# Padding of the bucketed edge-row buffer: filling only each bucket's last tile and the tail of the buffer instead of all of it

A Trainium2 kernel in raw Bass, reviewed for correctness before it was run.

## The reference

~~~python
import numpy as np
import jax
import jax.numpy as jnp
def _softmax(x, axis=-1):
    return jax.nn.softmax(x, axis=axis)
def _gelu(x):
    return jax.nn.gelu(x, approximate=True)
def _silu(x):
    return jax.nn.silu(x)
def _sigmoid(x):
    return jax.nn.sigmoid(x)
def _layernorm(x, axis=-1, eps=1e-05):
    m = jnp.mean(x, axis=axis, keepdims=True)
    v = jnp.var(x, axis=axis, keepdims=True)
    return (x - m) / jnp.sqrt(v + eps)
def _scatter_add(tgt, idx, src, axis=0):
    return tgt.at[idx].add(src)
def _segment_sum(src, seg, n):
    return jax.ops.segment_sum(src, seg, n)
kernel_name = 'mk_gnn_preln_d1_gnn_r8_563013'
def setup_inputs(seed: int=0):
    np.random.seed(seed)
    _w = jnp.asarray
    def _rec_inputs():
        import jax
        import jax.numpy as jnp
        _gk = jax.random.key(seed)
        x = -0.000202 + 1 * jax.random.normal(jax.random.fold_in(_gk, 1), (12500, 128), jnp.float32)
        _s = jax.random.randint(jax.random.fold_in(_gk, 2), (200000,), 0, 12500, jnp.int32)
        _d = jax.random.randint(jax.random.fold_in(_gk, 3), (200000,), 0, 12500, jnp.int32)
        _loop = jnp.arange(12500, dtype=jnp.int32)
        src = jnp.concatenate([_s, _d, _loop])
        dst = jnp.concatenate([_d, _s, _loop])
        _o = jnp.argsort(dst, stable=True)
        src = src[_o]
        dst = dst[_o]
        edge_attr_64 = 0.000189758 + 1.00013 * jax.random.normal(jax.random.fold_in(_gk, 11), (412500, 64), jnp.float32)
        return (x, src, dst, edge_attr_64)
    x, src, dst, edge_attr_64 = _rec_inputs()
    def _L0_gnn_setup():
        import jax, jax.numpy as jnp
        import numpy as np
        N_NODES = 6250
        N_EDGES = 100000
        F_NODE = 128
        F_EDGE = 64
        MSG = 32
        key = jax.random.key(seed)
        k1, k2, k3, k4, k5, k6, k7 = jax.random.split(key, 7)
        node_features = jax.random.normal(k1, (N_NODES, F_NODE), dtype=jnp.float32)
        edge_node_indices = jax.random.randint(k2, (2, N_EDGES), 0, N_NODES, dtype=jnp.int64)
        edge_features = jax.random.normal(k3, (N_EDGES, F_EDGE), dtype=jnp.float32)
        edge_in = 2 * F_NODE + F_EDGE
        node_in = F_NODE + MSG
        W_edge = jax.random.uniform(k4, (edge_in, MSG), dtype=jnp.float32, minval=-1.0, maxval=1.0) / np.sqrt(edge_in)
        b_edge = jax.random.uniform(k5, (MSG,), dtype=jnp.float32, minval=-1.0, maxval=1.0) / np.sqrt(edge_in)
        W_node = jax.random.uniform(k6, (node_in, F_NODE), dtype=jnp.float32, minval=-1.0, maxval=1.0) / np.sqrt(node_in)
        b_node = jax.random.uniform(k7, (F_NODE,), dtype=jnp.float32, minval=-1.0, maxval=1.0) / np.sqrt(node_in)
        return {'node_features': node_features, 'edge_node_indices': edge_node_indices, 'edge_features': edge_features, 'W_edge': W_edge, 'b_edge': b_edge, 'W_node': W_node, 'b_node': b_node}
    _L0_gnn_all = _L0_gnn_setup()
    _L0_gnn_in = {k: v for k, v in _L0_gnn_all.items() if k in ('W_edge', 'b_edge', 'W_node', 'b_node')}
    del _L0_gnn_all
    return {'x': x, 'src': src, 'dst': dst, 'edge_attr_64': edge_attr_64, 'L0_gnn_W_edge': _L0_gnn_in['W_edge'], 'L0_gnn_b_edge': _L0_gnn_in['b_edge'], 'L0_gnn_W_node': _L0_gnn_in['W_node'], 'L0_gnn_b_node': _L0_gnn_in['b_node']}
def reference(x, src, dst, edge_attr_64, L0_gnn_W_edge, L0_gnn_b_edge, L0_gnn_W_node, L0_gnn_b_node):
    import jax
    import jax.numpy as jnp
    def _L0_gnn_ref(node_features, edge_node_indices, edge_features, W_edge, b_edge, W_node, b_node):
        import jax, jax.numpy as jnp
        import numpy as np
        N_NODES = 6250
        N_EDGES = 100000
        F_NODE = 128
        F_EDGE = 64
        MSG = 32
        node0 = edge_node_indices[0]
        node1 = edge_node_indices[1]
        message_input = jnp.concatenate([node_features[node0], node_features[node1], edge_features], axis=1)
        messages = jax.nn.relu(message_input @ W_edge + b_edge)
        msg_sums = jax.ops.segment_sum(messages, node0, num_segments=node_features.shape[0])
        node_input = jnp.concatenate([node_features, msg_sums], axis=1)
        return jax.nn.relu(node_input @ W_node + b_node)
    edge_index = jnp.stack([src, dst])
    h = jnp.maximum(_layernorm(x, axis=-1), 0.0)
    x = x + _L0_gnn_ref(h, edge_index, edge_attr_64, L0_gnn_W_edge, L0_gnn_b_edge, L0_gnn_W_node, L0_gnn_b_node)
    return x
_drawn_inputs = setup_inputs
def setup_inputs(seed=0):
    import zlib
    import numpy as np
    out = dict(_drawn_inputs(seed))
    spreads = {}
    factors = {'L0_gnn_b_node': 2.749}
    for name, (base, spread) in spreads.items():
        noise = np.random.default_rng([zlib.crc32(name.encode()), seed]).standard_normal(out[name].shape)
        drawn = base * np.exp(spread * noise) if base else spread * noise
        out[name] = jnp.asarray(drawn.astype(out[name].dtype))
    for name, factor in factors.items():
        out[name] = (out[name] * factor).astype(out[name].dtype)
    return out
~~~

## The kernel before

This version passed the check below.

Parts that the change does not touch are left out, as marked.

~~~python
import concourse.bass as bass
from concourse import mybir
from contextlib import ExitStack
def gnn_layer(nc, x, src, dst, ef, w_edge, b_edge, w_node, b_node, y):
    f32, bf16, i32 = mybir.dt.float32, mybir.dt.bfloat16, mybir.dt.int32
    ALU = mybir.AluOpType
    ACT = mybir.ActivationFunctionType
    AX = mybir.AxisListType.X
    ds = bass.ds
    P = 128
    N, F = x.shape
    E, FE = ef.shape
    M = w_edge.shape[1]
    J = 4
    T = P * J
    NS = -(-E // T)
    LAST0 = E - T
    SEEN = (NS * T - E) // J
    assert (NS * T - E) % J == 0 and NS % 2 == 0
    SB = -(-NS // P)
    assert SB % 2 == 1 and SB >= 3
    NB = -(-N // P)
    NTAIL = N - (NB - 1) * P
    NS2 = -(-(E // T + NB + 1) // 12) * 12
    assert NS2 * T >= E + NB * (T - 1)
    ROWS = NS2 * T
    RW = M + 1
    SPARE = NB
    DG = 8
    DU = NB // DG + 1
    GC = 8
    DV = DU + DG
    assert DU * GC <= P and DU * DG > NB and DU * DG <= P
    CB = 14
    NC = NB // CB
    assert NC * CB == NB
    WC = F + 2 * M
    FG = 4
    NG = -(-NB // FG)
    rows = nc.dram_tensor("edge_rows", (ROWS, RW), f32, kind="Internal").ap()
    b_parts = nc.dram_tensor("b_parts", ((NB + 1) * P, 3 * M), bf16, kind="Internal").ap()
    b_rows = nc.dram_tensor("b_rows", (NB * P, M), f32, kind="Internal").ap()
    bucket_dram = nc.dram_tensor("bucket_of", (1, P * 8), i32, kind="Internal").ap()
    ctx = ExitStack()
    with ctx:
        def sb(name, shape, dt, where=ctx):
            return where.enter_context(nc.sbuf_tensor(name, shape, dt))
        def sem(name):
            return ctx.enter_context(nc.semaphore(name))
        psum = ctx.enter_context(nc.psum_tensor("psum", [P, 8, 512], f32))
        psumb = psum[:, :, :].bitcast(bf16)
        ident = sb("ident", [P, P], bf16)
        identf = sb("identf", [P, P], f32)
        ones = sb("ones", [P, P], bf16)
        onesf = sb("onesf", [P, P], f32)
        upper = sb("upper", [P, P], bf16)
        iota_i = sb("iota_i", [P, P], i32)
        part_i = sb("part_i", [P, 1], i32)
        sidx_i = sb("sidx_i", [P, 8], i32)
        iota = sb("iota", [P, P], bf16)
        iotaf = sb("iotaf", [P, P], f32)
        partf = sb("partf", [P, 1], f32)
        sidx = sb("sidx", [P, 8], f32)
        eps = sb("eps", [P, 1], f32)
        FILL = ROWS * RW // P // 96
        filler = sb("filler", [P, FILL], f32)
        assert 96 * P * FILL == ROWS * RW
        wcat = sb("wcat", [P, WC], f32)
        bias = sb("bias", [P, WC], f32)
        w_ef = sb("w_ef", [P, 2 * M], f32)
        w_sum = sb("w_sum", [P, FG, F], f32)
        hi_col = sb("hi_col", [P, SB * P, J], bf16)
        lo_col = sb("lo_col", [P, SB * P, J], bf16)
        dst_col = sb("dst_col", [P, SB * P, J], i32)
        rel_row = sb("rel_row", [P, SB, T], bf16)
        base = sb("base", [P, NB], f32)
        match = sb("match", [P, 1], f32)
        general_i = sb("general_i", [P, 1], i32)
        bucket_row = sb("bucket_row", [1, P * 8], i32)
        a_tab = sb("a_tab", [P, NB + 1, 3, M], bf16)
        ypart = sb("ypart", [P, NB, F], f32)
        consts, cast = sem("consts"), sem("cast")
        weights_in, idx_in, idx_clear = sem("weights_in"), sem("idx_in"), sem("idx_clear")
        w_clear = sem("w_clear")
        filled = sem("filled")
        dve_e, cols_t, cols_out = sem("dve_e"), sem("cols_t"), sem("cols_out")
        idx_rows, viol_ready, counted, buckets_ready = sem("idx_rows"), sem("viol_ready"), sem("counted"), sem("buckets_ready")
        dcols_out, count_mm, flag_mm = sem("dcols_out"), sem("count_mm"), sem("flag_mm")
        low_steps, digits_ready, digits_mm = sem("low_steps"), sem("digits_ready"), sem("digits_mm")
        bucket_out, bucket_in = sem("bucket_out"), sem("bucket_in")
        with ExitStack() as tmp:
            src_row = sb("src_row", [P, SB, T], i32, tmp)
            dst_row = sb("dst_row", [P, SB, T], i32, tmp)
            t1 = sb("t1", [P, SB, T], i32, tmp)
            t2 = sb("t2", [P, SB, T], i32, tmp)
            hi_row = sb("hi_row", [P, SB, T], bf16, tmp)
            lo_row = sb("lo_row", [P, SB, T], bf16, tmp)
            spans = sb("spans", [P, 4, SB], f32, tmp)
            viol = sb("viol", [P, 1], f32, tmp)
            violb = sb("violb", [P, 1], bf16, tmp)
            low = sb("low", [P, T], bf16, tmp)
            digits = ypart[:, :, :].bitcast(bf16).rearrange("p b f -> p (b f)")[:, 0:2 * DV * T]\
                .rearrange("p (k g v c) -> p k g v c", k=2, v=DV, c=GC)
            digit_i = sb("digit_i", [P, 4, P], i32, tmp)
            digit_f = sb("digit_f", [P, 4, P], f32, tmp)
            same_col = sb("same_col", [P, P], f32, tmp)
            upper_is = sb("upper_is", [P, P], f32, tmp)
            upper_next = sb("upper_next", [P, P], f32, tmp)
            pairs = sb("pairs", [P, DG * GC], f32, tmp)
            pair_sum = sb("pair_sum", [P, DG], f32, tmp)
            spread_sum = sb("spread_sum", [P, DU, DG], f32, tmp)
            c_f = sb("c_f", [P, 3, NB], f32, tmp)
            c_i = sb("c_i", [P, 2, NB], i32, tmp)
            cmp = sb("cmp", [P, 8, NB], f32, tmp)
            bk_f = sb("bk_f", [P, 8], f32, tmp)
            bk_i = sb("bk_i", [P, 8], i32, tmp)
            REST = NS - 1 - (SB - 1) * P
            block = tmp.enter_context(nc.Block())
            @block.sync
            def _(sp):
                full = (SB - 1) * P * T
                for row, arr in ((src_row, src), (dst_row, dst)):
                    sp.dma_start(row[:, 0:SB - 1, :], arr[0:full].rearrange("(b s e) -> s b e", s=P, e=T)).then_inc(idx_in, 16)
                sp.wait_ge(idx_clear, 2)
                for row, arr in ((src_row, src), (dst_row, dst)):
                    sp.dma_start(row[0:REST, SB - 1, :], arr[full:full + REST * T].rearrange("(s e) -> s e", e=T)).then_inc(idx_in, 16)
                    sp.dma_start(row[REST:REST + 1, SB - 1, :], arr[LAST0:E].rearrange("(s e) -> s e", e=T)).then_inc(idx_in, 16)
                sp.wait_ge(buckets_ready, 1)
                sp.dma_start(bucket_dram.rearrange("o (p c) -> (o p) c", c=8), bk_i[:, :]).then_inc(bucket_out, 16)
                sp.wait_ge(bucket_out, 16)
                sp.dma_start(bucket_row[:, :], bucket_dram).then_inc(bucket_in, 16)
                sp.wait_ge(bucket_in, 16)
            @block.gpsimd
            def _(pool):
                pool.memset(src_row[:, SB - 1, :], 0).then_inc(idx_clear, 1)
                pool.memset(dst_row[:, SB - 1, :], 0).then_inc(idx_clear, 1)
                pool.memset(filler[:, :], -1.0).then_inc(consts, 1)
                pool.memset(w_ef[:, :], 0.0).then_inc(w_clear, 1)
                pool.memset(w_sum[:, :, :], 0.0).then_inc(w_clear, 1)
                pool.memset(bias[:, F:F + M], 0.0).then_inc(w_clear, 1)
                pool.memset(ones[:, :], 1.0).then_inc(consts, 1)
                pool.memset(onesf[:, :], 1.0).then_inc(consts, 1)
                pool.memset(eps[:, :], 1e-5).then_inc(consts, 1)
                pool.memset(ident[:, :], 0.0).then_inc(consts, 1)
                pool.memset(identf[:, :], 0.0).then_inc(consts, 1)
                pool.iota(iota_i[:, :], pattern=[[1, P]], base=0, channel_multiplier=0).then_inc(consts, 1)
                pool.iota(part_i[:, :], pattern=[[0, 1]], base=0, channel_multiplier=1).then_inc(consts, 1)
                pool.iota(sidx_i[:, :], pattern=[[1, 8]], base=0, channel_multiplier=8).then_inc(consts, 1)
                pool.wait_ge(consts, 9)
                for m in (ident, identf):
                    pool.affine_select(out=m[:, :], in_=m[:, :], compare_op=ALU.not_equal, fill=1.0, base=0,
                                       pattern=[[-1, P]], channel_multiplier=1).then_inc(consts, 1)
                pool.affine_select(out=upper[:, :], in_=ones[:, :], compare_op=ALU.is_gt, fill=0.0, base=0,
                                   pattern=[[1, P]], channel_multiplier=-1).then_inc(consts, 1)
            @block.vector
            def _(dve):
                n = [0]
                def link(ins, signal=None):
                    if signal is not None:
                        ins.then_inc(signal, 1)
                        dve.wait_ge(signal, 1)
                        return
                    n[0] += 1
                    ins.then_inc(dve_e, 1)
                    dve.wait_ge(dve_e, n[0])
                v = nc.vector
                dve.wait_ge(consts, 12)
                v.tensor_copy(iota[:, :], iota_i[:, :]).then_inc(cast, 1)
                v.tensor_copy(iotaf[:, :], iota_i[:, :]).then_inc(cast, 1)
                v.tensor_copy(partf[:, :], part_i[:, :]).then_inc(cast, 1)
                v.tensor_copy(sidx[:, :], sidx_i[:, :]).then_inc(cast, 1)
                dve.wait_ge(idx_in, 16 * 6)
                link(v.tensor_single_scalar(t1[:, :, :], src_row[:, :, :], P.bit_length() - 1, ALU.arith_shift_right))
# ... lines 174 to 177 left out
                link(v.tensor_copy(dst_f, dst_row[:, :, :]), idx_rows)
                link(v.tensor_tensor(out=rel, in0=dst_f, in1=dst_f[:, :, 0:1].broadcast_to([P, SB, T]), op=ALU.subtract))
                for b in range(SB):
                    link(v.tensor_copy(rel_row[:, b, :].rearrange("s (j p) -> s p j", j=J),
                                       rel[:, b, :].rearrange("s (p j) -> s p j", j=J)))
                link(v.tensor_reduce(out=spans[:, 0, :], in_=rel, op=ALU.max, axis=AX))
                link(v.tensor_reduce(out=spans[:, 1, :], in_=rel, op=ALU.min, axis=AX))
                link(v.tensor_single_scalar(spans[:, 2, :], spans[:, 0, :], float(P), ALU.is_ge))
                link(v.tensor_single_scalar(spans[:, 3, :], spans[:, 1, :], 0.0, ALU.is_lt))
                link(v.tensor_reduce(out=viol[:, :], in_=spans[:, 2:4, :].rearrange("p a b -> p (a b)"), op=ALU.add, axis=AX))
                link(v.tensor_copy(violb[:, :], viol[:, :]), viol_ready)
                for b in range(SB):
# ... lines 190 to 192 left out
                dve.wait_ge(flag_mm, 1)
                link(v.tensor_scalar(viol[:, :], psum[:, 6, 0:1], 1.0, None, ALU.min))
                link(v.tensor_copy(general_i[:, :], viol[:, :]))
                link(v.scalar_tensor_tensor(out=match[:, :], in0=viol[:, :], scalar=0.5, in1=partf[:, :], op0=ALU.mult, op1=ALU.add))
                link(v.tensor_single_scalar(digit_i[:, 0, 0:1], part_i[:, :], GC.bit_length() - 1, ALU.arith_shift_right))
                link(v.tensor_single_scalar(digit_i[:, 1, 0:1], part_i[:, :], GC - 1, ALU.bitwise_and))
# ... lines 199 to 201 left out
                link(v.tensor_copy(digit_f[:, 2:4, :], digit_i[:, 2:4, :]))
                link(v.tensor_scalar(same_col[:, :], digit_f[:, 3, :], digit_f[:, 1, 0:1], None, ALU.is_equal))
                link(v.tensor_scalar(upper_is[:, :], digit_f[:, 2, :], digit_f[:, 0, 0:1], None, ALU.is_equal))
                link(v.tensor_scalar(digit_f[:, 2, :], digit_f[:, 2, :], 1.0, None, ALU.add))
                link(v.tensor_scalar(upper_next[:, :], digit_f[:, 2, :], digit_f[:, 0, 0:1], None, ALU.is_equal))
                link(v.tensor_tensor(out=upper_is[:, :], in0=upper_is[:, :], in1=upper_next[:, :], op=ALU.subtract))
                def digits_of(b, k, last=False):
                    dve.wait_ge(cols_out, 2 * (b + 1))
                    if last:
                        v.memset(hi_col[0:SEEN, NS - 1, :], float(P - 1)).then_inc(low_steps, 1)
                        dve.wait_ge(low_steps, 3 * b + 1)
                        v.memset(hi_col[:, NS:SB * P, :], float(P - 1)).then_inc(low_steps, 1)
                        dve.wait_ge(low_steps, 3 * b + 2)
                    n = 2 * last
# ... lines 216 to 224 left out
                    for d in range(DU):
                        v.tensor_scalar(digits[:, k, :, d, :], grouped, float(d * DG), None, ALU.is_ge)
                    dve.wait_ge(low_steps, 3 * b + n + 3)
                    for d in range(DG):
                        ins = v.tensor_scalar(digits[:, k, :, DU + d, :], low[:, :].rearrange("p (g c) -> p g c", c=GC),
                                              float(d), None, ALU.is_equal)
                    ins.then_inc(digits_ready, 1)
                digits_of(0, 0)
# ... lines 233 to 238 left out
                dve.wait_ge(digits_mm, SB)
                link(v.tensor_tensor(out=pairs[0:rc, :], in0=psum[0:rc, 7, 0:DG * GC], in1=same_col[0:rc, 0:DG * GC], op=ALU.mult))
                link(v.tensor_reduce(out=pair_sum[0:rc, :], in_=pairs[0:rc, :].rearrange("p (d c) -> p d c", c=GC), op=ALU.add, axis=AX))
                link(v.tensor_tensor(out=spread_sum[0:rc, :, :], in0=pair_sum[0:rc, :].unsqueeze(1).broadcast_to([rc, DU, DG]),
                                     in1=upper_is[0:rc, 0:DU * DG].rearrange("p (u d) -> p u d", d=DG), op=ALU.mult), counted)
                dve.wait_ge(count_mm, 1)
                link(v.tensor_scalar(c_f[:, 0, :], psum[:, 6, 0:NB], float(T - 1), None, ALU.add))
                link(v.tensor_copy(c_i[:, 0, :], c_f[:, 0, :]))
                link(v.tensor_single_scalar(c_i[:, 1, :], c_i[:, 0, :], T.bit_length() - 1, ALU.arith_shift_right))
                link(v.tensor_copy(c_f[:, 0, :], c_i[:, 1, :]))
                link(v.tensor_tensor_scan(out=c_f[:, 1, :], data0=onesf[:, 0:NB], data1=c_f[:, 0, :], initial=0.0,
                                          op0=ALU.mult, op1=ALU.add))
                link(v.tensor_tensor(out=cmp[:, :, :], in0=c_f[:, 1:2, :].broadcast_to([P, 8, NB]),
                                     in1=sidx[:, :].unsqueeze(2).broadcast_to([P, 8, NB]), op=ALU.is_le))
                link(v.tensor_tensor(out=c_f[:, 2, :], in0=c_f[:, 1, :], in1=c_f[:, 0, :], op=ALU.subtract))
                link(v.tensor_scalar(base[:, :], c_f[:, 2, :], float(T), None, ALU.mult))
                link(v.tensor_reduce(out=bk_f[:, :], in_=cmp[:, :, :], op=ALU.add, axis=AX))
                link(v.tensor_copy(bk_i[:, :], bk_f[:, :]), buckets_ready)
            @block.tensor
            def _(pe):
                pe.wait_ge(consts, 12)
                pe.wait_ge(idx_rows, 1)
                for b in range(SB):
                    if b >= 2:
                        pe.wait_ge(cols_out, 2 * (b - 1))
                        pe.wait_ge(dcols_out, b - 1)
                    for bank, row, idn in ((0, hi_row, ident), (2, lo_row, ident), (4, t1[:, :, :].bitcast(f32), identf)):
                        for j in range(J):
                            out = psum[:, 4 + b % 2, j * P:(j + 1) * P] if bank == 4 else psumb[:, bank + b % 2, j * P:(j + 1) * P]
                            last = nc.tensor.transpose(out, row[:, b, :].rearrange("s (p j) -> s j p", j=J)[:, j, :], idn[:, :])
                    last.then_inc(cols_t, 1)
                pe.wait_ge(viol_ready, 1)
                nc.tensor.matmul(psum[:, 6, 0:1], ones[:, :], violb[:, :], start=True, stop=True).then_inc(flag_mm, 1)
                def count(b, k, first=False, last_block=False):
                    pe.wait_ge(digits_ready, b + 1)
                    for g in range(T // GC):
                        last = nc.tensor.matmul(psum[0:DU * GC, 7, 0:DG * GC],
# ... lines 276 to 283 left out
                        count(2 * i + k, k)
                count(SB - 1, 0, last_block=True)
                pe.wait_ge(counted, 1)
                nc.tensor.matmul(psum[:, 6, 0:DU * DG], onesf[0:DU * GC, :], spread_sum[0:DU * GC, :, :].rearrange("p u d -> p (u d)"),
                                 start=True, stop=True).then_inc(count_mm, 1)
            @block.scalar
            def _(act):
                act.wait_ge(w_clear, 3)
                act.dma_start(wcat[:, 0:F], w_node[0:F, :]).then_inc(weights_in, 16)
                act.dma_start(wcat[:, F:F + M], w_edge[0:F, :]).then_inc(weights_in, 16)
                act.dma_start(wcat[:, F + M:WC], w_edge[F:2 * F, :]).then_inc(weights_in, 16)
                for q in range(2):
                    act.dma_start(w_ef[q * FE:(q + 1) * FE, q * M:(q + 1) * M], w_edge[2 * F:2 * F + FE, :]).then_inc(weights_in, 16)
                for q in range(FG):
                    act.dma_start(w_sum[q * M:(q + 1) * M, q, :], w_node[F:F + M, :]).then_inc(weights_in, 16)
                act.dma_start(bias[:, 0:F], b_node.unsqueeze(0).broadcast_to([P, F])).then_inc(weights_in, 16)
                act.dma_start(bias[:, F + M:WC], b_edge.unsqueeze(0).broadcast_to([P, M])).then_inc(weights_in, 16)
                act.wait_ge(consts, 1)
                reps = ROWS * RW // (P * FILL)
                act.dma_start(rows.rearrange("r c -> (r c)").rearrange("(p a c) -> p a c", p=P, c=FILL),
                              filler[:, :].unsqueeze(1).broadcast_to([P, reps, FILL])).then_inc(filled, 16)
                for b in range(SB):
                    act.wait_ge(cols_t, b + 1)
                    for bank, col in ((0, hi_col), (2, lo_col)):
                        nc.scalar.copy(col[:, b * P:(b + 1) * P, :],
                                       psumb[:, bank + b % 2, 0:T].rearrange("p (j s) -> p s j", j=J)).then_inc(cols_out, 1)
        x_in = [sem("x_in0"), sem("x_in1")]
        pool_turns = sem("pool_turns")
        row_sum, mean, centred, sq_done = sem("row_sum"), sem("mean"), sem("centred"), sem("sq_done")
        sq_sum, std_done, inv_std = sem("sq_sum"), sem("std_done"), sem("inv_std")
        h_ready, ht_t, ht_out = sem("h_ready"), sem("ht_t"), sem("ht_out")
        node_mm, node_out = sem("node_mm"), sem("node_out")
        part_h, part_r, part_m, part_l = sem("part_h"), sem("part_r"), sem("part_m"), sem("part_l")
        rows_stored, parts_stored = sem("rows_stored"), sem("parts_stored")
        spare_clear, spare_out, tabs_done = sem("spare_clear"), sem("spare_out"), sem("tabs_done")
        with ExitStack() as tmp:
            NODE_BANKS = 4
            xb = sb("xb", [P, 2, CB, F], f32, tmp)
            xc = sb("xc", [P, CB, F], f32, tmp)
# ... lines 323 to 331 left out
            def over_chunks(eng, step):
                with eng.Fori(0, NC - 1) as c:
                    step(c, True)
                step(NC - 1, False)
            @block.sync
            def _(sp):
# ... lines 338 to 372 left out
            def _(dve):
# ... lines 374 to 377 left out
                def bc(i):
                    return stat[:, i, :].unsqueeze(2).broadcast_to([P, CB, F])
                def centre(c):
                    xs = xb[:, ds(c % 2, 1), :, :].rearrange("p o b f -> p (o b) f")
                    dve.wait_ge(x_in[0], 32 * ((c + 2) // 2))
                    if not isinstance(c, int) or c >= 1:
                        dve.wait_ge(x_in[1], 32 * ((c + 1) // 2))
                    link(v.tensor_reduce(out=stat[:, 0, :], in_=xs, op=ALU.add, axis=AX), row_sum, c)
                    link(v.tensor_scalar(stat[:, 1, :], stat[:, 0, :], 1.0 / F, None, ALU.mult), mean, c)
                    v.tensor_tensor(out=xc[:, :, :], in0=xs, in1=bc(1), op=ALU.subtract).then_inc(centred, 1)
                def square_sum(c):
                    dve.wait_ge(sq_done, c + 1)
                    v.tensor_reduce(out=stat[:, 2, :], in_=sq[:, :, :], op=ALU.add, axis=AX).then_inc(sq_sum, 1)
                def scale(c, previous):
                    dve.wait_ge(std_done, c + 1)
                    link(v.reciprocal(stat[:, 4, :], stat[:, 3, :]), inv_std, c)
                    if previous:
                        dve.wait_ge(ht_t, c * CB)
                    v.tensor_tensor(out=hn[:, :, :], in0=xc[:, :, :], in1=bc(4), op=ALU.mult).then_inc(h_ready, 1)
                def chunk(c, following):
                    for b in range(CB):
# ... lines 399 to 421 left out
            def _(pe):
                pe.wait_ge(weights_in, 16 * (5 + FG + 2))
                with pe.Fori(0, NC) as c:
                    pe.wait_ge(h_ready, c + 1)
                    def transpose(b):
                        if b >= 2:
                            pe.wait_ge(ht_out, c * CB + (b - 1))
                        nc.tensor.transpose(psum[:, b % 2, 0:P], hn[:, b, :], identf[:, :]).then_inc(ht_t, 1)
                    transpose(0)
                    for b in range(CB):
# ... lines 432 to 475 left out
        with ExitStack() as tmp:
# ... lines 477 to 483 left out
            pos_f = sb("pos_f", [P, J], f32, tmp)
            pos = sb("pos", [P, 2, J], i32, tmp)
            rec = sb("rec", [P, 2, J, RW], f32, tmp)
            gat = sb("gat", [P, 2, J, M], f32, tmp)
            gidx = sb("gidx", [P, 2, J], i32, tmp)
            block = tmp.enter_context(nc.Block())
            def in_pairs(eng, step):
# ... lines 491 to 503 left out
            @block.sync
            def _(sp):
                def step(i, k):
                    t, e0 = 2 * i + k, start_of(i, k)
                    later = not (isinstance(i, int) and i == 0)
                    if later:
                        sp.wait_ge(ef_t, t - 1)
                    sp.dma_start(eft_in[:, k, :, :].rearrange("p j f -> p (j f)"),
                                 ef[ds(e0, T), :].rearrange("(p j) f -> p (j f)", j=J)).then_inc(ef_in[k], 16)
                    first = sp.value_load(dst[ds(e0, 1)].rearrange("(a b) -> a b", a=1), min_val=0, max_val=N - 1)
                    if later:
                        sp.wait_ge(pre, t - 1)
                    sp.dma_start(bwin[:, k, :, :].rearrange("p t m -> p (t m)"), b_parts[ds(first, P), :]).then_inc(bw_in[k], 16)
                in_pairs(sp, step)
            @block.gpsimd
            def _(pool):
                pool.memset(gat[:, :, :, :], 0.0).then_inc(g_clear, 1)
                pool.wait_ge(g_clear, 1)
                pool.wait_ge(filled, 16)
                def step(i, k, general):
                    t = 2 * i + k
                    later = not (isinstance(i, int) and i == 0)
                    if general:
                        if later:
                            pool.wait_ge(rec_ready, t - 1)
                        pool.tensor_copy(gidx[:, k, :], dst_col[:, ds(t, 1), :].rearrange("p o j -> p (o j)")).then_inc(gidx_ready, 1)
                        pool.wait_ge(gidx_ready, t + 1)
                        pool.sem_inc(pool_turns, 1)
                        for j in range(J):
                            pool.indirect_dma_start(out=gat[:, k, j, :], out_offset=None, in_=b_rows[:, :],
                                                    in_offset=bass.IndirectOffsetOnAxis(ap=gidx[:, k, j:j + 1], axis=0))\
                                .then_inc(gathered_dma, 16)
                        pool.wait_ge(gathered_dma, 16 * J * (t + 1))
                        pool.sem_inc(gathered, 1)
                    pool.wait_ge(pos_ready, t + 1)
                    pool.wait_ge(lo_ready, t + 1)
                    pool.wait_ge(rec_ready, t + 1)
                    pool.sem_inc(pool_turns, 1)
                    for j in range(J):
                        pool.indirect_dma_start(out=rows[:, :], out_offset=bass.IndirectOffsetOnAxis(ap=pos[:, k, j:j + 1], axis=0),
                                                in_=rec[:, k, j, :], in_offset=None,
                                                bounds_check=ROWS - 1, oob_is_err=False).then_inc(scattered[k], 16)
                flag = pool.value_load(general_i[0:1, 0:1], min_val=0, max_val=1)
                with pool.If(flag != 0):
                    in_pairs(pool, lambda i, k: step(i, k, True))
                with pool.Else():
                    pool.sem_inc(gathered, NS)
                    in_pairs(pool, lambda i, k: step(i, k, False))
                for k in range(2):
                    pool.wait_ge(scattered[k], 16 * J * (NS // 2))
            @block.tensor
            def _(pe):
                te = nc.tensor
                def spread(i, k):
# ... lines 558 to 564 left out
                    for q in range(2):
                        last = te.transpose(psum[:, k, q * P:(q + 1) * P],
                                            eft_in[:, k, 2 * q:2 * q + 2, :].rearrange("p j f -> p (j f)"), identf[:, :])
                    last.then_inc(ef_t, 1)
                    if later:
                        pe.wait_ge(window, t - 1)
                    te.matmul(psum[:, 2 + k, :], ident[:, ds(t % P, 1)].broadcast_to([P, P]),
                              rel_row[:, ds(t // P, 1), :].rearrange("s o e -> s (o e)"), start=True, stop=True).then_inc(rel_bc, 1)
                def step(i, k):
# ... lines 574 to 579 left out
                    if later:
                        pe.wait_ge(ranks_read, t - 1)
                    te.matmul(cum[:, 0:J * NB], upper[:, :], h, start=True, stop=False)
                    te.matmul(cum[:, J * NB:(J + 1) * NB], ones[:, :], h[:, (J - 1) * NB:], start=False, stop=False)
                    te.matmul(cum[:, NB:J * NB], ones[:, :], h[:, 0:(J - 1) * NB], start=False, stop=False)
                    for d in range(2, J + 1):
                        last = te.matmul(cum[:, d * NB:(J + 1) * NB], ones[:, :], h[:, 0:(J + 1 - d) * NB], start=False, stop=d == J)
                    last.then_inc(ranks, 1)
                    out = psum[:, 6 + k, 0:J * M]
# ... lines 589 to 591 left out
                    for q in range(2):
                        te.matmul(out[:, q * 2 * M:(q + 1) * 2 * M], eft[:, k, q * P:(q + 1) * P], w_ef[:, :], start=q == 0, stop=False)
                    pe.wait_ge(window, t + 1)
                    pe.wait_ge(bw_in[k], 16 * (i + 1))
                    for j in range(J):
                        for part in range(3):
                            last = te.matmul(out[:, j * M:(j + 1) * M], win[:, k, j * P:(j + 1) * P], bwin[:, k, part, :],
                                             start=False, stop=j == J - 1 and part == 2)
                    last.then_inc(pre, 1)
                spread(0, 0)
                in_pairs(pe, step)
            @block.scalar
            def _(act):
                def step(i, k):
# ... lines 606 to 611 left out
                    if later:
                        act.wait_ge(scattered[k], 16 * J * i)
                    nc.scalar.copy(rec[:, k, :, M:RW], lo_col[:, ds(t, 1), :].rearrange("p o j -> p j o")).then_inc(lo_ready, 1)
                in_pairs(act, step)
            @block.vector
            def _(dve):
                v = nc.vector
                def onehots(i, k):
# ... lines 620 to 624 left out
                    if later:
                        dve.wait_ge(pre, t - 1)
                    v.tensor_scalar(win[:, k, :], psum[:, 2 + k, :], match[:, 0:1], None, ALU.is_equal).then_inc(window, 1)
                    if later:
                        dve.wait_ge(ranks, t - 1)
# ... lines 630 to 633 left out
                def step(i, k):
# ... lines 635 to 641 left out
                    v.tensor_tensor(out=s1[:, :, :], in0=cum[:, 0:J * NB].rearrange("p (j b) -> p j b", j=J),
                                    in1=base[:, :].unsqueeze(1).broadcast_to([P, J, NB]), op=ALU.add).then_inc(dve_p, 1)
                    dve.wait_ge(dve_p, 3 * t + 1)
                    v.tensor_tensor(out=base[:, :], in0=base[:, :], in1=cum[:, J * NB:(J + 1) * NB], op=ALU.add).then_inc(ranks_read, 1)
                    v.tensor_tensor(out=s2[:, :, :], in0=s1[:, :, :], in1=hot[:, k, :, :], op=ALU.mult).then_inc(dve_p, 1)
                    dve.wait_ge(pre, t + 1)
                    dve.wait_ge(gathered, t + 1)
                    if later:
                        dve.wait_ge(scattered[k], 16 * J * i)
                    v.tensor_tensor(out=rec[:, k, :, 0:M], in0=psum[:, 6 + k, 0:J * M].rearrange("p (j m) -> p j m", j=J),
                                    in1=gat[:, k, :, :], op=ALU.add).then_inc(rec_ready, 1)
                    dve.wait_ge(dve_p, 3 * t + 2)
                    v.tensor_reduce(out=pos_f[:, :], in_=s2[:, :, :], op=ALU.add, axis=AX).then_inc(dve_p, 1)
                    dve.wait_ge(dve_p, 3 * t + 3)
                    tail = isinstance(i, int) and t == NS - 1
# ... lines 657 to 666 left out
        U = 2
        J2 = U * J
        BODY = 6
        STEPS = NS2 // U
# ... lines 671 to 678 left out
        with ExitStack() as tmp:
# ... lines 680 to 716 left out
            POOLS = 2
# ... lines 718 to 810 left out
            def _(dve):
# ... lines 812 to 814 left out
                def add_sum(k, bs, u, signal):
                    a = acc[:, ds(bs[u], 1), :].rearrange("p o m -> p (o m)")
                    v.tensor_tensor(out=a, in0=a, in1=psum[:, 4 + k % 2, u * M:(u + 1) * M], op=ALU.add).then_inc(signal, 1)
                def flat(t):
                    return t.rearrange("p j m -> p (j m)")
                def step(g, k):
# ... lines 821 to 826 left out
                    if inside(*ahead):
                        before_one_hot(dve, *ahead)
                        n = J2 - POOLS
                        v.tensor_tensor(out=lhot[:, ahead[1], 0:n, :], in0=iota[:, :].unsqueeze(1).broadcast_to([P, n, P]),
                                        in1=numbers(ahead[1])[:, 0:n, :].broadcast_to([P, n, P]), op=ALU.is_equal).then_inc(lo_hot[0], 1)
                    if inside(*shift(g, k, -1)):
                        q = (k - 1) % BODY
# ... lines 834 to 836 left out
                        v.scalar_tensor_tensor(out=flat(msgr[:, q % 2, :, :]), in0=flat(msg[:, q % 2, :, :]), scalar=0.0,
                                               in1=flat(msgp[:, q, 0, :, :]), op0=ALU.max, op1=ALU.subtract).then_inc(msg_r, 1)
                    if done:
                        dve.wait_ge(sum_mm, s - 3)
# ... lines 841 to 843 left out
                    if inside(g, k):
# ... lines 845 to 847 left out
                        v.tensor_tensor(out=msg[:, k % 2, :, :], in0=psum[:, 2 + k % 2, 0:J2 * M].rearrange("p (j m) -> p j m", j=J2),
                                        in1=rec2[:, k, :, :, 0:M].rearrange("p u j m -> p (u j) m"), op=ALU.add).then_inc(msg_sum, 1)
                    if done:
                        dve.wait_ge(acc_first, s - 3)
# ... lines 852 to 855 left out
        with ExitStack() as tmp:
# ... lines 857 to 859 left out
            LB = NB - (NG - 1) * FG
# ... lines 861 to 892 left out
            def _(pe):
                def step(g, k, nb):
                    later = not (isinstance(g, int) and g < 2)
                    pe.wait_ge(sums_cp, g + 1)
                    if later:
                        pe.wait_ge(sums_out, g - 1)
                    nc.tensor.transpose(psum[:, k, 0:P], cp[:, k, :], identf[:, :]).then_inc(sums_t, 1)
                    pe.wait_ge(sums_out, g + 1)
                    if later:
# ... lines 902 to 921 left out
            def _(dve):
                v = nc.vector
                dve.wait_ge(x_again, 32)
                def step(g, k, nb):
# ... lines 926 to 929 left out
                    v.tensor_tensor(out=z[:, k, 0:nb * F], in0=psum[:, 2 + k, 0:nb * F],
                                    in1=ypart[:, ds(g * FG, nb), :].rearrange("p q f -> p (q f)"), op=ALU.add).then_inc(z_ready, 1)
                    dve.wait_ge(z_ready, g + 1)
                    xg = xf[:, ds(g, 1), 0:nb, :].rearrange("p o q f -> p (o q f)")
# ... lines 934 to 936 left out
def kernel(x, src, dst, edge_attr_64, L0_gnn_W_edge, L0_gnn_b_edge, L0_gnn_W_node, L0_gnn_b_node):
# ... lines 938 to 945 left out
    for name, a in ins.items():
        a = np.ascontiguousarray(a)
        arrays[name] = a
        aps.append(nc.dram_tensor(name, a.shape, mb.dt.from_np(a.dtype), kind="ExternalInput").ap())
    out = nc.dram_tensor("y", tuple(x.shape), mb.dt.float32, kind="ExternalOutput").ap()
# ... lines 951 to 954 left out
~~~

## The change

Every slot of `edge_rows` that no edge is scattered to must hold -1.0. The old code wrote the whole buffer, about 61 MB, before the scatter. The new code writes only what can stay unscattered. Those slots lie in the last 512-row tile of each node bucket, whose index comes from the running tile counts and which Pool fills with eight indirect DMAs, and in everything from row `E // T * T` on, which ScalarE's queue fills with two plain DMAs. The scatter phase waits for both fills.

~~~diff
--- before.py
+++ after.py
@@ -61,11 +61,11 @@
         iotaf = sb("iotaf", [P, P], f32)
         partf = sb("partf", [P, 1], f32)
         sidx = sb("sidx", [P, 8], f32)
         eps = sb("eps", [P, 1], f32)
-        FILL = ROWS * RW // P // 96
-        filler = sb("filler", [P, FILL], f32)
-        assert 96 * P * FILL == ROWS * RW
+        PR = 64
+        PIECES = T // PR
+        filler = sb("filler", [P, PR * RW], f32)
         wcat = sb("wcat", [P, WC], f32)
         bias = sb("bias", [P, WC], f32)
         w_ef = sb("w_ef", [P, 2 * M], f32)
         w_sum = sb("w_sum", [P, FG, F], f32)
@@ -75,20 +75,22 @@
         rel_row = sb("rel_row", [P, SB, T], bf16)
         base = sb("base", [P, NB], f32)
         match = sb("match", [P, 1], f32)
         general_i = sb("general_i", [P, 1], i32)
+        last_i = sb("last_i", [P, PIECES], i32)
         bucket_row = sb("bucket_row", [1, P * 8], i32)
         a_tab = sb("a_tab", [P, NB + 1, 3, M], bf16)
         ypart = sb("ypart", [P, NB, F], f32)
         consts, cast = sem("consts"), sem("cast")
         weights_in, idx_in, idx_clear = sem("weights_in"), sem("idx_in"), sem("idx_clear")
         w_clear = sem("w_clear")
-        filled = sem("filled")
+        end_filled, last_filled = sem("end_filled"), sem("last_filled")
         dve_e, cols_t, cols_out = sem("dve_e"), sem("cols_t"), sem("cols_out")
         idx_rows, viol_ready, counted, buckets_ready = sem("idx_rows"), sem("viol_ready"), sem("counted"), sem("buckets_ready")
         dcols_out, count_mm, flag_mm = sem("dcols_out"), sem("count_mm"), sem("flag_mm")
         low_steps, digits_ready, digits_mm = sem("low_steps"), sem("digits_ready"), sem("digits_mm")
         bucket_out, bucket_in = sem("bucket_out"), sem("bucket_in")
+        last_ready = sem("last_ready")
         with ExitStack() as tmp:
             src_row = sb("src_row", [P, SB, T], i32, tmp)
             dst_row = sb("dst_row", [P, SB, T], i32, tmp)
             t1 = sb("t1", [P, SB, T], i32, tmp)
@@ -110,8 +112,9 @@
             pair_sum = sb("pair_sum", [P, DG], f32, tmp)
             spread_sum = sb("spread_sum", [P, DU, DG], f32, tmp)
             c_f = sb("c_f", [P, 3, NB], f32, tmp)
             c_i = sb("c_i", [P, 2, NB], i32, tmp)
+            last_f = sb("last_f", [P, NB + 2], f32, tmp)
             cmp = sb("cmp", [P, 8, NB], f32, tmp)
             bk_f = sb("bk_f", [P, 8], f32, tmp)
             bk_i = sb("bk_i", [P, 8], i32, tmp)
             REST = NS - 1 - (SB - 1) * P
@@ -151,8 +154,14 @@
                     pool.affine_select(out=m[:, :], in_=m[:, :], compare_op=ALU.not_equal, fill=1.0, base=0,
                                        pattern=[[-1, P]], channel_multiplier=1).then_inc(consts, 1)
                 pool.affine_select(out=upper[:, :], in_=ones[:, :], compare_op=ALU.is_gt, fill=0.0, base=0,
                                    pattern=[[1, P]], channel_multiplier=-1).then_inc(consts, 1)
+                pool.wait_ge(last_ready, 1)
+                for q in range(PIECES):
+                    pool.indirect_dma_start(out=rows.rearrange("(u r) w -> u (r w)", r=PR),
+                                            out_offset=bass.IndirectOffsetOnAxis(ap=last_i[0:NB, q:q + 1], axis=0),
+                                            in_=filler[0:NB, :], in_offset=None,
+                                            bounds_check=ROWS // PR - 1, oob_is_err=False).then_inc(last_filled, 16)
             @block.vector
             def _(dve):
                 n = [0]
                 def link(ins, signal=None):
@@ -253,8 +262,14 @@
                 link(v.tensor_tensor(out=c_f[:, 2, :], in0=c_f[:, 1, :], in1=c_f[:, 0, :], op=ALU.subtract))
                 link(v.tensor_scalar(base[:, :], c_f[:, 2, :], float(T), None, ALU.mult))
                 link(v.tensor_reduce(out=bk_f[:, :], in_=cmp[:, :, :], op=ALU.add, axis=AX))
                 link(v.tensor_copy(bk_i[:, :], bk_f[:, :]), buckets_ready)
+                link(v.tensor_tensor(out=last_f[:, 0:NB], in0=c_f[:, 1, :], in1=identf[:, 0:NB], op=ALU.mult))
+                link(v.tensor_reduce(out=last_f[:, NB:NB + 1], in_=last_f[:, 0:NB], op=ALU.add, axis=AX))
+                link(v.tensor_scalar(last_f[:, NB + 1:NB + 2], last_f[:, NB:NB + 1], 1.0, -1.0, ALU.max, ALU.add))
+                link(v.scalar_tensor_tensor(out=last_f[:, 0:PIECES], in0=last_f[:, NB + 1:NB + 2].broadcast_to([P, PIECES]),
+                                            scalar=float(PIECES), in1=iotaf[:, 0:PIECES], op0=ALU.mult, op1=ALU.add))
+                link(v.tensor_copy(last_i[:, :], last_f[:, 0:PIECES]), last_ready)
             @block.tensor
             def _(pe):
                 pe.wait_ge(consts, 12)
                 pe.wait_ge(idx_rows, 1)
@@ -298,11 +313,13 @@
                     act.dma_start(w_sum[q * M:(q + 1) * M, q, :], w_node[F:F + M, :]).then_inc(weights_in, 16)
                 act.dma_start(bias[:, 0:F], b_node.unsqueeze(0).broadcast_to([P, F])).then_inc(weights_in, 16)
                 act.dma_start(bias[:, F + M:WC], b_edge.unsqueeze(0).broadcast_to([P, M])).then_inc(weights_in, 16)
                 act.wait_ge(consts, 1)
-                reps = ROWS * RW // (P * FILL)
-                act.dma_start(rows.rearrange("r c -> (r c)").rearrange("(p a c) -> p a c", p=P, c=FILL),
-                              filler[:, :].unsqueeze(1).broadcast_to([P, reps, FILL])).then_inc(filled, 16)
+                behind = rows[E // T * T:ROWS, :].rearrange("r c -> (r c)").rearrange("(p a) -> p a", p=P)
+                reps = behind.shape[1] // (PR * RW)
+                act.dma_start(behind[:, 0:reps * PR * RW].rearrange("p (a c) -> p a c", c=PR * RW),
+                              filler[:, :].unsqueeze(1).broadcast_to([P, reps, PR * RW])).then_inc(end_filled, 16)
+                act.dma_start(behind[:, reps * PR * RW:], filler[:, 0:behind.shape[1] - reps * PR * RW]).then_inc(end_filled, 16)
                 for b in range(SB):
                     act.wait_ge(cols_t, b + 1)
                     for bank, col in ((0, hi_col), (2, lo_col)):
                         nc.scalar.copy(col[:, b * P:(b + 1) * P, :],
@@ -518,9 +535,10 @@
             @block.gpsimd
             def _(pool):
                 pool.memset(gat[:, :, :, :], 0.0).then_inc(g_clear, 1)
                 pool.wait_ge(g_clear, 1)
-                pool.wait_ge(filled, 16)
+                pool.wait_ge(end_filled, 16 * 2)
+                pool.wait_ge(last_filled, 16 * PIECES)
                 def step(i, k, general):
                     t = 2 * i + k
                     later = not (isinstance(i, int) and i == 0)
                     if general:
~~~

## The check

The check is the build for the chip, then a run in the instruction-level simulator with its race detector on. The run must end, and the outputs must be finite and agree with the reference within bounds. The ways it can end:

A. it passes
B. a data race: two accesses to the same memory (SBUF, PSUM or DRAM) that nothing orders, a PSUM bank conflict among them
C. a semaphore race: a wait that different increments can meet, or an increment or clear that is not ordered with a wait and can change what the wait sees
D. deadlock or hang: instructions wait on each other for ever, whether the build finds the cycle, the simulator stops, or the run times out
E. NaN or inf turns up in an output or on the way
F. wrong values: finite, but they differ from the reference by more than the check allows
G. a read of memory that was never written or still holds another tile's data, or an access out of bounds
H. the build refuses the kernel: no space, an operand or instruction that the hardware rules do not allow, or a check of the builder such as low-precision accumulation
I. the chip stops the program with an error

## The review, before the run

Sizes: N=12500, E=412500, T=512, NS=806, SB=7, NB=98, NS2=912, ROWS=466944, RW=33, PR=64, PIECES=8.

**Coverage.** Bucket b owns ceil(count/T) tiles, and only its last tile can hold padding. The total tile count is at least ceil(E/T)=806, and `behind` starts at tile 805, so every unused tile up to 911 is filled. No row stays unwritten.

**Index arithmetic.** `c_f[:, 1, :]` is the inclusive tile count, the same on every partition. Multiplying by `identf[:, 0:NB]` and reducing leaves bucket p's end on partition p. `ALU.max` with 1, then adding -1, gives the last tile. Times 8 plus `iotaf[:, 0:8]` gives the 64-row unit, below 7296 and exact in fp32. The view `"(u r) w -> u (r w)"` matches it, and the bound is 7295.

**DVE chain.** Each new step goes through `link`, so its RAW and WAR hazards are closed. `iotaf` is the second `cast` increment, ahead of `partf` and `sidx`, which this block already used.

**Tail shapes.** `behind` has 54784 rows, or 14124 floats per partition. `reps`=6 covers 12672, and the remaining 1452 fit in the 2112-float filler. The two plain DMAs are disjoint.

**Semaphores.** `end_filled` gets 2×16=32 and the wait is `16 * 2`. `last_filled` gets 8×16=128 and the wait is `16 * PIECES`. `last_ready` gets one increment. Pool's added wait closes no cycle, since DVE needs only Pool increments issued before it.

**Lifetime.** `filler` and `last_i` live in `ctx`, so DMAs still in flight when the first block ends read live memory. `last_f` is temporary, but only DVE touches it.

**Space.** By a sum of the visible allocations, the first block needs about 210,000 bytes per partition. The Trainium skill's SBUF page gives about 208 KiB (212,992 bytes) usable. It fits narrowly. Later blocks are partly hidden.

**Fill against scatter.** Pool waits for both fills before any scatter into `rows`, so final values do not depend on which fill landed last.

**Fill against fill: the least trusted place.** The ScalarE-queue DMAs write every row from 412160 on, meaning tiles 805 to 911. The Pool indirect DMAs write the last tile of all 98 buckets.

A typical bucket has about 128×33=4224 edges, so 9 tiles, and the whole set ends near tile 877. Buckets from about 89 or 90 up to 97 therefore have their last tile at 805 or beyond. About eight or nine tiles of `edge_rows` are written by both fills.

What orders the two? Pool issues after `pool.wait_ge(last_ready, 1)`. That reaches back through DVE, `cols_out` and ScalarE's copies to the *issue* of the tail DMAs. Their *completion* is signalled only by `end_filled`, whose only visible wait is `pool.wait_ge(end_filled, 16 * 2)` in the later block, after the indirect DMAs were issued. The Trainium skill's DMA page says only the completion semaphore orders one DMA after another.

So this is an unordered write-write pair on the same DRAM bytes, from two queues. Both write -1.0 and the tail fill probably finishes much earlier, so the numbers would be right. A happens-before detector looks at neither values nor likely timing.

The old kernel had one fill, and every scatter waited on `filled`. Its concurrent scatters hit distinct rows on one queue, so its pass does not show that indirect writes go unchecked. The pair would escape only if the detector ignores indirect DRAM destinations or tests only overlap in simulated time. Starting the tail behind the real last tile, or waiting on `end_filled` before the indirect fill, would close it.

**Other indirect conflicts.** All buckets are non-empty for these inputs, so the 8×98 target units are distinct.

Chances: A 0.30, B 0.58, C 0.02, D 0.02, E 0.01, F 0.01, G 0.02, H 0.03, I 0.01.

Forecast: B

## The result

The version failed with a data race.

~~~text
RaceCondition: Single-core race (core 0)
WRITE(edge_rows) without proper synchronization with prior op WRITE(edge_rows) that updates end_filled to 16, but this WRITE only waited on end_filled >= 0. Both are SDMA packets (numbered per (queue, engine) ring, over the whole run, in the order their producers registered them): prior is packets on HWDGE queue of Activation (qActDynamicHW) engines 0,1,2,3,4,5,6,7,8,9,10,11,12,13,14,15 (#11 on engine 0); current is packet #0 on SWDGE queue 0 (qPoolDynamic) engine 12: different DMA queues, and nothing but a waited semaphore orders packets across queues. Remedy: wait the earlier DMA's semaphore [cut]
Prior Instruction I-893 : ACT DMACopy wait:S[consts]>=1 out=[dt.float32@edge_rows_set+13601280:[[14124, 128], [2112, 6], [1, 2112]]] in=[dt.float32@filler_set:[[2112, 128], [0, 6], [1, 2112]]] queue=qActDynamicHW mode=Copy oob_is_err=True cce_op=AluOpType.bypass single_packet=False ant_dge_precooked=True  update:S[end_filled]+=16
Current Instruction I-91 :  PL DMACopy out=[dt.float32@edge_rows_set:[[2112, 7296], [1, 2112]]] in=[dt.float32@filler_set:[[2112, 98], [1, 2112]], dt.int32@last_i_set:[[8, 98], [1, 1]], R[Pool_val_7295_89]] queue=qPoolDynamic mode=Copy oob_is_err=False cce_op=AluOpType.bypass single_packet=False ant_dge_precooked=False  update:S[last_filled]+=16
~~~

## The repair

A later version passed the same check. Against the failing version:

~~~diff
--- before.py
+++ after.py
@@ -150,18 +150,19 @@
                 pool.iota(part_i[:, :], pattern=[[0, 1]], base=0, channel_multiplier=1).then_inc(consts, 1)
                 pool.iota(sidx_i[:, :], pattern=[[1, 8]], base=0, channel_multiplier=8).then_inc(consts, 1)
                 pool.wait_ge(consts, 9)
                 for m in (ident, identf):
                     pool.affine_select(out=m[:, :], in_=m[:, :], compare_op=ALU.not_equal, fill=1.0, base=0,
                                        pattern=[[-1, P]], channel_multiplier=1).then_inc(consts, 1)
                 pool.affine_select(out=upper[:, :], in_=ones[:, :], compare_op=ALU.is_gt, fill=0.0, base=0,
                                    pattern=[[1, P]], channel_multiplier=-1).then_inc(consts, 1)
                 pool.wait_ge(last_ready, 1)
+                pool.wait_ge(end_filled, 16 * 2)
                 for q in range(PIECES):
                     pool.indirect_dma_start(out=rows.rearrange("(u r) w -> u (r w)", r=PR),
                                             out_offset=bass.IndirectOffsetOnAxis(ap=last_i[0:NB, q:q + 1], axis=0),
                                             in_=filler[0:NB, :], in_offset=None,
                                             bounds_check=ROWS // PR - 1, oob_is_err=False).then_inc(last_filled, 16)
             @block.vector
             def _(dve):
                 n = [0]
                 def link(ins, signal=None):
@@ -530,19 +531,18 @@
                     first = sp.value_load(dst[ds(e0, 1)].rearrange("(a b) -> a b", a=1), min_val=0, max_val=N - 1)
                     if later:
                         sp.wait_ge(pre, t - 1)
                     sp.dma_start(bwin[:, k, :, :].rearrange("p t m -> p (t m)"), b_parts[ds(first, P), :]).then_inc(bw_in[k], 16)
                 in_pairs(sp, step)
             @block.gpsimd
             def _(pool):
                 pool.memset(gat[:, :, :, :], 0.0).then_inc(g_clear, 1)
                 pool.wait_ge(g_clear, 1)
-                pool.wait_ge(end_filled, 16 * 2)
                 pool.wait_ge(last_filled, 16 * PIECES)
                 def step(i, k, general):
                     t = 2 * i + k
                     later = not (isinstance(i, int) and i == 0)
                     if general:
                         if later:
                             pool.wait_ge(rec_ready, t - 1)
                         pool.tensor_copy(gidx[:, k, :], dst_col[:, ds(t, 1), :].rearrange("p o j -> p (o j)")).then_inc(gidx_ready, 1)
                         pool.wait_ge(gidx_ready, t + 1)
~~~

## Which parts matter

Each of these was run through the same check:

- only the part of the repair at lines 159 to 159 (from `for q in range(PIECES):`) of the failing version: passed the check
- only the part of the repair at lines 539 to 539 (from `pool.wait_ge(end_filled, 16 * 2)`) of the failing version: failed with a data race, as before

## Why

Two fills write the same rows of `edge_rows` from two DMA queues, and no wait on the first fill's completion lies between them.

The first fill is ScalarE's. `behind = rows[E // T * T:ROWS, :]` starts at row 805×512 = 412160. In floats that is 412160×33 = 13601280, the offset in the tool's `edge_rows_set+13601280`. Each of the 128 partitions takes 54784/128 = 428 rows, or 14124 floats. The first DMA writes 6×64 = 384 of those rows and the second writes the other 44. Each adds 16 to `end_filled`.

The second fill is Pool's. Its eight indirect DMAs write the last tile of every bucket, one 64-row unit per bucket and per `q`.

The overlap does not depend on the draw. All tiles together hold E = 412500 edges, so there are at least ceil(412500/512) = 806 of them. The self-loops put at least one edge in every bucket, so the last tile of bucket 97 has index total−1, which is at least 805. That tile lies inside `behind` for any input of this shape. Buckets shortly before it overlap too when their last tile is 805 or later.

Directly before `for q in range(PIECES):` Pool waits with `pool.wait_ge(last_ready, 1)`; its one earlier wait in this block, on `consts`, counts Pool's own instructions. The wait on `last_ready` goes back through DVE and `cols_out` to ScalarE's copies, which come after the two `dma_start` calls in ScalarE's program. It therefore shows that the tail DMAs were issued, not that they landed. Only `end_filled` shows that, and Pool first waits for it in the later block, after all eight indirect DMAs have been issued.

The message says the same. The prior write `updates end_filled to 16`, which is the first tail DMA. The current one `only waited on end_filled >= 0`. Its index operand is `last_i_set` with no offset, which is column 0, so it is the DMA of `q` = 0. The queues are `qActDynamicHW` and `qPoolDynamic`. The Trainium skill's DMA page likewise says that the completion semaphore is what orders one DMA after another.

The line that removes the fault is the added `pool.wait_ge(end_filled, 16 * 2)` in front of the `q` loop. Alone it passed. It is a real ordering: 32 is reached only when both tail DMAs have completed, and only then does Pool issue the first indirect write. A wait for 16 would not show that: both DMAs add to this one semaphore, so increments from both can make up the 16 before either has fully landed, and a piece can also meet rows of the second DMA. The wait closes no cycle, because ScalarE issues both DMAs before the copies that `last_ready` already depends on.

The other part, which deletes the same wait from the later block, has nothing to do with the cure. Alone it failed with a data race as before. Once the early wait stands, the later one is redundant: Pool has already passed it in program order, and no shown line lowers `end_filled`.

The evidence does not settle whether the detector compares the rows really addressed or the whole `edge_rows` pattern that it prints for the indirect write. The rows overlap either way. The eight indirect DMAs among themselves raised no report in the passing runs.

## On a chip

By the code, this race should do no harm to values on a chip: both fills copy from `filler`, which the shown code sets to -1.0 once, and the failing version waits for both before any scatter into `rows`, so either landing order leaves -1.0. In that sense the checker objects to a missing order that the data happens to hide. No chip run is shown.

## The review in hindsight

The review was right. The step that decided it was to ask what orders the two fills and to separate issue from completion: `last_ready` "reaches back through DVE, `cols_out` and ScalarE's copies to the *issue* of the tail DMAs", while completion "is signalled only by `end_filled`". It also named the cure, a wait on `end_filled` before the indirect fill, and it did not let equal values count as order.

One real weakness is that it took the overlap from a typical bucket ("A typical bucket has about 128×33=4224 edges"), as if it hung on the draw. Its own coverage paragraph already held the proof: at least 806 tiles in all, and a tail that starts at tile 805. With every bucket non-empty, the last bucket's last tile is always in the tail.

Its other remedy, "Starting the tail behind the real last tile", is less simple than it sounds. That tile is known only at run time, while `behind` is a fixed slice. That remedy was not run.

## What to carry to other kernels

When one full-buffer fill is split into a fixed region and a region addressed at run time, work out the extreme index of each and see whether they can meet. If they can, the second writer must be ordered after the first one's completion before it issues, for example directly or through a chain of waits that holds a wait for the full count of the first one's completion semaphore; a chain of waits that leads back only to the first DMA's issue does not order the writes. A wait on both before the next consumer orders the consumer, not the two writers, and equal data does not satisfy the race detector.
